# A change to a kernel

A Trainium2 kernel in Tile. Each change is traced through the code before it is run; then its result is given, and at the end why.

## The inputs

From the reference program:

~~~python
kernel_name = 'mk_cond_seq_d4_seqx_r2_1ec00c'
~~~

The reference program's inputs, by name, type and shape:

~~~text
x: float32 [8, 512, 512]
condB_dt: float32 [8]
itok_B_34_63: int32 [8]
fside_Bx16xSxS_0: float32 [8, 16, 512, 512]
itok_B_0_7: int32 [8]
condB_safetyscore: float32 [8]
mask_Bx1xSxS_bk0: bool [8, 1, 512, 512]
L0_cond_A_grid: float32 [2, 512, 512]
L0_cond_B_grid: float32 [3, 512, 512]
L1_cond_W_ada: float32 [512, 1024]
L1_cond_b_ada: float32 [1024]
L1_cond_Wq: float32 [512, 512]
L1_cond_bq: float32 [512]
L1_cond_Wk: float32 [512, 512]
L1_cond_bk: float32 [512]
L1_cond_Wv: float32 [512, 512]
L1_cond_bv: float32 [512]
L1_cond_Wo: float32 [512, 512]
L1_cond_bo: float32 [512]
L1_cond_W1: float32 [512, 2048]
L1_cond_b1: float32 [2048]
L1_cond_W2: float32 [2048, 512]
L1_cond_b2: float32 [512]
L1_cond_g2: float32 [512]
L1_cond_beta2: float32 [512]
L2_cond_Wi: float32 [8, 512, 2048]
L2_cond_bi: float32 [8, 2048]
L2_cond_Wo: float32 [8, 2048, 512]
L2_cond_bo: float32 [8, 512]
L2_cond_gamma: float32 [8, 512]
L2_cond_beta: float32 [8, 512]
L3_cond_U: float32 [512, 32]
L3_cond_V: float32 [512, 32]
L3_cond_safety_bias: float32 [512]
L3_cond_gate_w1: float32 [128, 512]
L3_cond_gate_b1: float32 [128]
L3_cond_gate_w2: float32 [1, 128]
L3_cond_gate_b2: float32 [1]
L3_cond_resp_w: float32 [512, 32]
L3_cond_resp_b: float32 [512]
~~~

## The kernel

This version passes the check below. Parts that the changes do not touch are left out, as marked.

~~~python
import math
from contextlib import ExitStack
import numpy as np
import concourse.bass as bass
import concourse.tile as tile
from concourse import mybir
from concourse.masks import make_identity
from concourse._compat import with_exitstack
F32 = mybir.dt.float32
BF16 = mybir.dt.bfloat16
I32 = mybir.dt.int32
U8 = mybir.dt.uint8
# ... lines 13 to 15 left out
PSUM = bass.MemoryType.PSUM
NB = 8
S = 512
D = 512
P = 128
R = 4
# ... lines 22 to 29 left out
LN_EPS = 1e-5
# ... lines 31 to 33 left out
def fused_kernel(ctx: ExitStack, tc: tile.TileContext, a: dict):
    nc = tc.nc
    const = ctx.enter_context(tc.tile_pool(name="const", bufs=1))
    small = ctx.enter_context(tc.tile_pool(name="small", bufs=4))
    xp = ctx.enter_context(tc.tile_pool(name="xp", bufs=1))
    ident = const.tile([P, P], F32, name="ident")
    make_identity(nc, ident)
    mhalf = const.tile([P, R], F32, name="mhalf")
    nc.gpsimd.memset(mhalf, -0.5)
# ... lines 43 to 49 left out
        return xp.tile([P, R, D], F32, name=f"x{b}", tag=f"x{b % 4}", bufs=1)
    xt = {0: x_home(0)}
    wo8 = ctx.enter_context(tc.tile_pool(name="w8", bufs=1))
    def rstd_of(var, eps, n, tag, pin):
# ... lines 54 to 56 left out
        pin(nc.gpsimd.tensor_tensor(r, v, mhalf[:, :n], ALU.pow))
        return r
    def layernorm(dst, src, eps, tag, pin=lambda i: i):
        n = len(src)
        st = small.tile([P, n, 6], F32, name=f"{tag}_st", tag=f"{tag}_st")
        mv = small.tile([P, n, 2], F32, name=f"{tag}_mv", tag=f"{tag}_mv")
        for r in range(n):
            pin(nc.vector.bn_stats(st[:, r, :], src[r]))
            pin(nc.vector.bn_aggr(mv[:, r, :], st[:, r, :]))
        rs = rstd_of(mv[:, :, 1], eps, n, tag, pin)
        for r in range(n):
            pin(
                nc.vector.tensor_scalar(
                    dst[r], src[r], mv[:, r, 0:1], rs[:, r : r + 1], ALU.subtract, ALU.mult
# ... lines 71 to 73 left out
        xp.tile([P, KC, D], F32, name=f"wada{h}", tag=f"x{2 + h}", bufs=1) for h in range(2)
# ... lines 75 to 113 left out
    def embed(ps):
        pe = ps.tile([P, 2 * KC, NB], F32, name="pe")
# ... lines 116 to 135 left out
    dram = ctx.enter_context(tc.tile_pool(name="x1_dram", bufs=1, space=bass.MemoryType.DRAM))
# ... lines 137 to 153 left out
    grid = grid_stage(
        tc, a, const, small, dram, xt[0], mhalf, ident, load_wada, load_w, load_rows, embed,
# ... lines 156 to 164 left out
    x1d = [dram.tile([P, R, D], F32, name=f"x1d_{b}") for b in range(NB)]
    first = attention_stage(
        tc, a, small, xp, xt, x_home, x1d, grid, ident, sc1, shift, io, wo8, w, (bqk, bvc, bo),
        g2, mhalf, load_w, load_late,
    )
    mlp_stage(tc, a, small, xp, io, wo8, x1d, ident, eidx, sigs, layernorm, rstd_of, phalf, wl3, g2, b1, first)
def w8(pool, name):
    return pool.tile([P, KC, D], F32, name=name, tag="w8", bufs=4)
# ... lines 173 to 176 left out
def grid_stage(
    tc, a, const, small, dram, x, mhalf, ident, load_wada, load_w, load_rows, embed,
    embed_bias, embed_out,
):
    nc = tc.nc
    pin = tc.keep_in_program_order
# ... lines 183 to 187 left out
        pin(nc.tensor.matmul(out, lhsT=lhsT, rhs=rhs, start=start, stop=stop))
    with ExitStack() as ctx:
        cp = ctx.enter_context(tc.tile_pool(name="coef", bufs=1))
        gp = ctx.enter_context(tc.tile_pool(name="edge", bufs=1))
        ps = ctx.enter_context(tc.tile_pool(name="l0_ps", bufs=1, space=PSUM))
# ... lines 193 to 212 left out
        with tc.tile_pool(name="raw", bufs=1) as rp:
# ... lines 214 to 251 left out
            for i in range(4):
                pec = ps.tile([N, 3, W + 2], F32, name=f"pec_{i}", tag="pec", bufs=2)
# ... lines 254 to 267 left out
        acc = [ps.tile([P, D], F32, name=f"l0_{r}") for r in range(R)]
        def add(rows, side=0, sign=0, first=False, last=False):
            for r in (0, 3, 1, 2):
                o = r + side
                turn = 1 + o // R if o in (-1, R) else 1
                mm(acc[r], zi[:, sign, turn : turn + P], rows(o % R), first, last)
# ... lines 274 to 280 left out
        hg = ps.tile([P, 2, 2, 3], F32, name="hg")
        for i in range(2):
            for k, (r, turn) in enumerate(((R - 1, 0), (0, 2))):
                mm(
                    hg[:, k, i, :], zi[:, 0, turn : turn + P],
# ... lines 286 to 408 left out
        pe = embed(ps)
        embed_bias()
        pin(nc.vector.tensor_scalar(dth, dth, 0.5, None, ALU.mult))
        st = small.tile([P, R, 6], F32, name="ln0_st", tag="ln0_st", bufs=1)
        mv = small.tile([P, R, 2], F32, name="ln0_mv", tag="ln0_mv", bufs=1)
# ... lines 414 to 432 left out
        def stats(r):
            pin(nc.vector.bn_stats(st[:, r, :], x[:, r, :]))
            pin(nc.vector.bn_aggr(mv[:, r, :], st[:, r, :]))
# ... lines 436 to 439 left out
        rs = small.tile([P, R], F32, name="ln0_r", tag="ln0_r", bufs=1)
        pin(nc.vector.tensor_scalar(rs, mv[:, :, 1], LN_EPS, None, ALU.add))
        pin(nc.gpsimd.tensor_tensor(rs, rs, mhalf, ALU.pow))
        for r in range(R):
            pin(
                nc.vector.tensor_scalar(
                    x[:, r, :], x[:, r, :], mv[:, r, 0:1], rs[:, r : r + 1], ALU.subtract, ALU.mult
# ... lines 447 to 449 left out
    return dict(coefs=coefs, gab=gab, gte=gte, dth=dth, xed=xed)
def attention_stage(
    tc, a, small, xp, xt, x_home, x1d, grid, ident, sc1, shift, io, wo8, w, rows,
    g2, mhalf, load_w, load_late,
):
    nc = tc.nc
    with ExitStack() as ctx:
        wp = ctx.enter_context(tc.tile_pool(name="aw", bufs=1, reuse_waits="tile"))
        pp = ctx.enter_context(tc.tile_pool(name="ap", bufs=2, reuse_waits="tile"))
        ps = ctx.enter_context(tc.tile_pool(name="a_ps", bufs=1, space=PSUM, reuse_waits="tile"))
        pin = tc.keep_in_program_order
# ... lines 461 to 466 left out
        def add_bv():
            pb = ps.tile([P, D], F32, name="pb", tag="m")
# ... lines 469 to 483 left out
        def x1_in(b, c):
            tag, bufs = ("tr", 2) if b or c < 2 else (f"s{c}", 1)
            tr = ps.tile([P, R, P], F32, name=f"xtr_{b}_{c}", tag=tag, bufs=bufs)
            for r in range(R):
                tp(tr[:, r, :], xt[b][:, r, c * P : (c + 1) * P])
            t = io.tile([P, S], F32, name=f"x1_{b}_{c}", tag="x1", bufs=4)
            tv, trv = t.rearrange("f (p r) -> f p r", r=R), tr.rearrange("f r p -> f p r")
            g, h = sc1[:, c, b : b + 1], shift[:, c, b : b + 1]
            if c % 2:
                pin(nc.scalar.activation(tv, trv, AF.Identity, bias=h, scale=g))
            else:
                pin(nc.vector.tensor_scalar(tv, trv, g, h, ALU.mult, ALU.add))
            x1s[b, c] = t
        def x1_back(b, r):
            tr = ps.tile([P, KC, P], F32, name=f"xb_{b}_{r}", tag="tr", bufs=2)
            for c in range(KC):
                tp(tr[:, c, :], x1s[b, c][:, r::R])
            pin(
                nc.vector.tensor_tensor(
                    xt[b][:, r, :], tr.rearrange("p c f -> p (c f)"), bo, ALU.add
# ... lines 504 to 510 left out
        def q_block(b, c, tag="m"):
            pr = ps.tile([P, S], F32, name=f"pq_{b}_{c}", tag=tag)
            half = block(
                pr, lambda k: w["Wq"][:, k, c * P : (c + 1) * P], lambda k: x1s[b, k]
            )
            yield half(0)
            yield half(1)
            t = pp.tile([P, S], F32, name=f"qt_{b}_{c}", tag="qt")
            pin(
                nc.vector.tensor_scalar(
                    t.rearrange("f (r p) -> f r p", r=R), pr.rearrange("f (p r) -> f r p", r=R),
                    bqk[:, 0, c : c + 1], QSCALE, ALU.add, ALU.mult,
                )
            )
            qs[b, c] = t
        def k_block(b, c, tag="m", turn=None):
            pr = ps.tile([P, S], F32, name=f"pk_{b}_{c}", tag=tag)
            for k in range(KC):
                mm(
                    pr, w["Wk"][:, k, c * P : (c + 1) * P], x1s[b, k], k == 0, k == KC - 1
                )
                if k == 1 or k == (2 if turn else 3):
                    yield
                if turn and k == 2:
                    turn(0)
                    turn(1)
            t = pp.tile([P, S], F32, name=f"kt_{b}_{c}", tag="kt")
            pin(nc.scalar.activation(t, pr, AF.Identity, bias=bqk[:, 1, c : c + 1]))
            ks[b, c] = t
            if turn:
                turn(2)
                turn(3)
        def v_block(b, m, tag="m", bufs=1):
            pr = ps.tile([P, D], F32, name=f"pv_{b}_{m}", tag=tag, bufs=bufs)
            half = block(
                pr,
                lambda k: x1s[b, k][:, m * P : (m + 1) * P],
                lambda k: w["Wv"][:, k, :],
            )
            yield half(0)
            yield half(1)
            t = io.tile([P, D], F32, name=f"v_{b}_{m}", tag=f"v{m}", bufs=2)
            pin(nc.scalar.copy(t, pr))
            vs[b, m] = t
        def o_block(b, r, tag="m"):
            o = ps.tile([P, D], F32, name=f"o_{b}_{r}", tag=tag)
            half = block(
                o, lambda k: cts[b, k][:, r * P : (r + 1) * P], lambda k: w["Wo"][:, k, :]
            )
            yield half(0)
            yield half(1)
            pin(nc.vector.tensor_tensor(xt[b][:, r, :], o, xt[b][:, r, :], ALU.add))
        gs = {}
        L, M = slice(0, D - 1), slice(1, D)
        def gv(out, x, y, op):
            pin(nc.vector.tensor_tensor(out, x, y, op))
            gs["last"] = out[:, 0, 0:1] if len(out.shape) == 3 else out[:, 0:1]
        def coef(n, key, p):
            if key == "e":
                t = xt[n][:, 2 * p : 2 * p + 2, :]
            else:
                tag, bufs = ("gq", 2) if key == "q" else ("gc", 3)
                t = pp.tile([P, 2, D], F32, name=f"g{key}_{n}_{p}", tag=tag, bufs=bufs)
            rows, o = grid["coefs"][key], 2 * p
            if key == "g":
                rows = rows[2 : S + 2, :]
            elif key == "q" and p == 2:
# ... lines 578 to 581 left out
            gs[n, key, p] = t
        def grid_f(n):
# ... lines 584 to 588 left out
                pin(nc.sync.dma_start(f[o : o + m, R + 1, :], rows[o + 1 : o + 1 + m, 0, :]))
            pin(nc.sync.dma_start(f[0:1, 0, :], rows[0:1, 0, :]))
            pin(nc.sync.dma_start(f[P - 1 : P, R + 1, :], rows[P - 1 : P, R - 1, :]))
            gs[n, "f"] = f
        def grid_loads(n, j):
            if j == -2:
                xt[n] = x_home(n)
                grid_f(n)
            for k, key, p in (
                (-2, "q", 0), (-2, "q", 1), (-1, "e", 0), (-1, "c", 0), (1, "g", 0), (2, "a", 0),
                (4, "b", 0), (4, "q", 2), (6, "e", 1), (7, "c", 1), (8, "g", 1), (9, "a", 1),
                (10, "b", 1),
            ):
                if j == k:
                    coef(n, key, p)
        def grid_gate(i):
            t = gs.pop("last", None)
            if t is not None:
                g = small.tile([P, 1], F32, name=f"gate_{i}", tag="gate", bufs=2)
                pin(nc.gpsimd.tensor_tensor(g, t, t, ALU.add))
        def grid_ghosts(n):
            f = gs[n, "f"]
            m1 = small.tile([P, R, 2, 4], F32, name=f"m1_{n}", tag="gm1", bufs=1)
            m2 = small.tile([P, R + 2, 2, 3], F32, name=f"m2_{n}", tag="gm2", bufs=1)
            def times(out, x, y):
                pin(nc.vector.tensor_tensor(out, x, y, ALU.mult))
            for i in range(2):
                o = 508 * i
                times(m1[:, :, i, :], grid["gab"][:, :, i, :], f[:, 1 : R + 1, o : o + 4])
                o = 509 * i
                times(m2[:, :, i, :], grid["gte"][:, :, i, :], f[:, :, o : o + 3])
            e1 = small.tile([P, R, 2], F32, name=f"e1_{n}", tag="ge1", bufs=2)
            e2 = small.tile([P, R + 2, 2], F32, name=f"e2_{n}", tag="ge2", bufs=1)
            pin(nc.vector.tensor_reduce(e1, m1, AX.X, ALU.add))
            pin(nc.vector.tensor_reduce(e2, m2, AX.X, ALU.add))
            gv(e1, e1, e2[:, 2 : R + 2, :], ALU.add)
            gv(e1, e1, e2[:, 0:R, :], ALU.subtract)
            gs[n, "ghost"] = e1
        def grid_op(n, op):
            key, p = op[0], int(op[1])
            f = gs[n, "f"]
            rows = slice(2 * p, 2 * p + 2)
            e = xt[n][:, rows, :] if p < 2 else None
            if key == "q":
                t = gs[n, "q", p]
                gv(t, t, f[:, rows, :], ALU.mult)
            elif key in "egcab":
                o = 2 * p + dict(e=0, g=2).get(key, 1)
                t = gs[n, key, p]
                gv(t, t, f[:, o : o + 2, :], ALU.mult)
            elif key == "w":
                t = gs[n, "q", p]
                gv(t, gs[n, "q", p + 1], t, ALU.subtract)
            elif key in "CG":
                gv(e, e, gs.pop((n, key.lower(), p)), ALU.add)
            elif key == "+":
                gv(e[:, :, L], e[:, :, L], gs[n, "q", p][:, :, M], ALU.add)
            elif key == "-":
                gv(e[:, :, M], e[:, :, M], gs.pop((n, "q", p))[:, :, L], ALU.subtract)
            elif key == "A":
                gv(e[:, :, M], e[:, :, M], gs.pop((n, "a", p))[:, :, L], ALU.add)
            elif key == "B":
                gv(e[:, :, L], e[:, :, L], gs.pop((n, "b", p))[:, :, M], ALU.add)
            elif key == "x":
                ends = e[:, :, 0 : D : D - 1]
                gv(ends, ends, gs[n, "ghost"][:, rows, :], ALU.add)
                pin(
                    nc.vector.scalar_tensor_tensor(
                        e, e, grid["dth"][:, n : n + 1], f[:, 2 * p + 1 : 2 * p + 3, :],
                        ALU.mult, ALU.add,
                    )
                )
                gs["last"] = e[:, 0, 0:1]
                pin(nc.scalar.activation(e, e, AF.Relu))
                x, k = ((xt[n][0:1, 0, :], n), (xt[n][P - 1 : P, R - 1, :], NB + n))[p]
                pin(nc.scalar.dma_start(x, grid["xed"][k : k + 1, :]))
            elif key == "s":
                st = small.tile([P, 2, 6], F32, name=f"gst_{n}_{p}", tag="gst", bufs=2)
                mv = small.tile([P, 2, 2], F32, name=f"gmv_{n}_{p}", tag="gmv", bufs=2)
                rs = small.tile([P, 2], F32, name=f"grs_{n}_{p}", tag="grs", bufs=2)
# ... lines 669 to 675 stand in the diff
                sh = small.tile([P, 2], F32, name=f"gsh_{n}_{p}", tag="gsh", bufs=2)
                pin(
                    nc.vector.scalar_tensor_tensor(sh, mv[:, :, 0], -1.0, rs, ALU.mult, ALU.mult)
                )
                for r in range(2):
                    pin(
                        nc.scalar.activation(
                            e[:, r, :], e[:, r, :], AF.Identity, bias=sh[:, r : r + 1],
                            scale=rs[:, r : r + 1],
                        )
                    )
        GRID = {
            0: "q0 q1", 1: "e0 | w0", 2: "c0 hh C0", 3: "+0", 4: "-0 g0", 5: "G0 |", 6: "a0 A0",
            7: "b0 B0", 8: "x0 q2", 9: "e1 | w1 c1", 10: "C1 +1", 11: "-1 g1", 12: "G1 s0",
            13: "a1 | n0 A1 b1", 14: "B1 x1", 15: "s1", 16: "n1",
        }
        def grid_sums(n, j, late=True, early=True):
            ops = GRID.get(j, "")
            if "|" in ops and not (late and early):
                ops = ops.split("|")[late]
            elif not late:
                ops = ""
            for op in ops.replace("|", "").split():
                if op == "hh":
                    grid_ghosts(n)
                else:
# ... lines 702 to 708 stand in the diff
                j = i - (16 * (n - 1) - 8)
                if -2 <= j <= 16:
                    f(n, j)
        head, h0, hT0, wi0 = {}, {}, {}, {}
        def head_load(t):
# ... lines 714 to 721 stand in the diff
            st = small.tile([P, R, 6], F32, name="h0_st", tag="h0_st", bufs=1)
            mv = small.tile([P, R, 2], F32, name="h0_mv", tag="h0_mv", bufs=1)
# ... lines 724 to 743 stand in the diff
                    h0[r], head["x"][:, r, :], AF.Identity, bias=head["sh"][:, r : r + 1],
                    scale=rs[:, r : r + 1],
                )
# ... lines 747 to 753 stand in the diff
                nc.vector.tensor_scalar(
                    hT0[c], tr.rearrange("f r p -> f (r p)"), g2[:, 0, c : c + 1],
                    g2[:, 1, c : c + 1], ALU.mult, ALU.add,
                )
            )
        def grid_early(j):
            grid_sums(1, j)
            grid_loads(1, j)
        def fill(b, t):
            n = b + 1
            jobs = []
            if b == 0:
                if t == 0:
                    homes = (("m", 1), ("tr", 2), ("tr", 2), ("ctx", 1))
                    for m in range(4):
                        jobs.append(v_block(0, m, *homes[m]))
                        jobs.append(grid_early(j) for j in (m + 3,))
                    jobs.append(grid_early(7) for _ in range(1))
                    jobs.append(mask_out(0, r) for r in (2, 3))
                elif t == 2:
                    jobs.append(add_bv() for _ in range(1))
                elif t in (3, 4, 6, 7):
                    jobs.append(x1_back(0, (3, 4, 6, 7).index(t)) for _ in range(1))
            if t in (0, 4, 8):
                jobs.append(q_block(b, t // 4 + 1))
# ... lines 779 to 788 stand in the diff
                    jobs.append(k_block(n, 0))
                else:
                    jobs.append(v_block(n, (10, 12, 14, 15).index(t)))
            if n < NB:
                if t in (11, 12, 13, 14):
                    jobs.append(x1_back(n, t - 11) for _ in range(1))
                if t >= 12:
                    jobs.append(load_mask(n, t - 12) for _ in range(1))
            elif t == 8:
                jobs.append(head_stats() for _ in range(1))
            elif t in (10, 11):
                jobs.append(head_norm(r) for r in (2 * t - 20, 2 * t - 19))
            elif t >= 12:
                jobs.append(head_turn(t - 12) for _ in range(1))
            for j in jobs:
                yield from j
        bias, ss, sums = {}, {}, {}
        pts, ctxs = {}, {}
        def load_bias(b, c, r):
            for u in range(2):
                hp = 2 * c + u
                bt = pp.tile([P, 2, S], F32, name=f"bt_{b}_{r}_{hp}", tag="bt", bufs=8)
                pin(
                    nc.sync.dma_start(
                        bt,
                        a["bias"][b, 2 * hp : 2 * hp + 2].rearrange("h (p r) k -> r p h k", r=R)[r],
                    )
                )
                bias[b, c, r, u] = bt
        def add_mask(b, c, r):
            for u in range(2):
                bt = bias[b, c, r, u]
                pin(
                    nc.gpsimd.tensor_tensor(
                        bt, bt, mask[b, r][:, None, :].to_broadcast([P, 2, S]), ALU.add
                    )
                )
        def scores(b, c, r):
            for i in range(4):
                s = ps.tile([P, S], F32, name=f"s_{b}_{c}_{r}_{i}", tag=f"s{i}")
                o = i * HD
                mm(
                    s, qs[b, c][o : o + HD, r * P : (r + 1) * P], ks[b, c][o : o + HD, :],
                    True, True,
                )
                ss[i] = s
            sums[b, c, r] = pp.tile([P, 4], F32, name=f"sums_{b}_{c}_{r}", tag="sums", bufs=8)
        def softmax(b, c, r, u):
            bt = bias[b, c, r, u]
            for i in range(2):
                h = 2 * u + i
                mn = small.tile([P, 1], F32, name=f"mn_{b}_{c}_{r}_{h}", tag=f"mn{h}")
                pin(
                    nc.vector.tensor_tensor_reduce(
                        bt[:, i, :], ss[h], bt[:, i, :], -1.0, 3.0e38, ALU.add, ALU.min, mn
                    )
                )
                pin(
                    nc.scalar.activation(
                        bt[:, i, :], bt[:, i, :], AF.Exp, bias=mn, scale=-1.0,
                        accum_out=sums[b, c, r][:, h : h + 1],
                    )
                )
        def turned(b, c, r, u):
            bt = bias.pop((b, c, r, u))
            for i in range(2):
                h = 2 * u + i
                if r % 2 == 0:
                    pts[b, c, r // 2, h] = pp.tile(
                        [P, KC, 2, P], F32, name=f"pt_{b}_{c}_{r}_{h}", tag=f"pt{h}", bufs=1
                    )
                pt = pts[b, c, r // 2, h]
# ... lines 861 to 867 stand in the diff
        def values(b, c, g):
            if g == 0:
                ctxs[b, c] = ps.tile([P, R, P], F32, name=f"ctx_{b}_{c}", tag="ctx")
            cx = ctxs[b, c]
            p4 = [pts.pop((b, c, g, i)) for i in range(4)]
            for k in range(KC):
                for i in range(4):
                    h = 4 * c + i
                    mm(
                        cx[i * HD : (i + 1) * HD, 2 * g : 2 * g + 2, :],
                        vs[b, k][:, h * HD : (h + 1) * HD], p4[i][:, k, :, :],
                        k == 0, k == KC - 1,
                    )
        def inverse(b, c, r):
            rs = small.tile([P, 4], F32, name=f"rs_{b}_{c}_{r}", tag="rs")
            pin(nc.vector.reciprocal(rs, sums.pop((b, c, r))))
            rw = pp.tile([P, 4, HD], F32, name=f"rw_{b}_{c}_{r}", tag="rw", bufs=4)
            pin(nc.scalar.copy(rw, rs[:, :, None].to_broadcast([P, 4, HD])))
            sums["w", b, c, r] = rw
        def divide(b, c):
            rb = ps.tile([P, R, P], F32, name=f"rb_{b}_{c}", tag="tr", bufs=2)
            for r in range(R):
                tp(rb[:, r, :], sums.pop(("w", b, c, r)).rearrange("p h d -> p (h d)"))
            rbs = pp.tile([P, S], F32, name=f"rbs_{b}_{c}", tag="rbs", bufs=1)
            pin(nc.scalar.copy(rbs, rb.rearrange("f r p -> f (r p)")))
            ct = pp.tile([P, S], F32, name=f"ct_{b}_{c}", tag="ct", bufs=5)
            pin(
                nc.vector.tensor_tensor(
                    ct, ctxs.pop((b, c)).rearrange("f r p -> f (r p)"), rbs, ALU.mult
                )
            )
            cts[b, c] = ct
        def drain(jobs):
            for _ in jobs:
                pass
        units = [(b, c, r) for b in range(NB) for c in range(KC) for r in range(R)]
        n = len(units)
        mask_in(0, 0)
        grid_loads(1, -2)
        load_bias(*units[0])
        load_w("Wv")
        grid_loads(1, -1)
        mask_in(0, 1)
        load_bias(*units[1])
        load_w("Wo")
        for c in range(KC):
            x1_in(0, c)
        grid_early(0)
        mask_out(0, 0)
        pin(nc.scalar.copy(bvr, bvc[:, :, None].to_broadcast([P, KC, P])))
        add_mask(*units[0])
        drain(q_block(0, 0))
        grid_early(1)
        drain(k_block(0, 0, "ctx"))
        mask_out(0, 1)
        load_bias(*units[2])
        mask_in(0, 2)
        mask_in(0, 3)
        load_late()
        grid_early(2)
        scores(*units[0])
        for i in range(n + 2):
            now = units[i] if i < n else None
            old = units[i - 1] if 1 <= i <= n else None
            two = units[i - 2] if i >= 2 else None
            jobs = fill(now[0], 4 * now[1] + now[2]) if now else iter(())
            grid_gate(i)
            if i + 1 < n:
                add_mask(*units[i + 1])
            grid_step(i - 1, grid_pow)
            pair = two and two[2] % 2 == 1
            if pair:
                values(two[0], two[1], two[2] // 2)
            for u in range(2):
                if old:
                    turned(*old, u)
                if now:
                    softmax(*now, u)
                next(jobs, None)
            drain(jobs)
            split = pair and two[2] == R - 1
            if split:
                grid_step(i, lambda n, j: grid_sums(n, j, late=False))
                divide(two[0], two[1])
            if old:
# ... lines 953 to 962 stand in the diff
                scores(*units[i + 1])
        for r in range(R):
            drain(o_block(NB - 1, r, ("m", "s0", "s1", "s2")[r]))
        nc.sync.dma_start(x1d[NB - 1], xt[NB - 1])
        head_load(16)
        return wi0, head["x"], hT0
def mlp_stage(tc, a, small, xp, io, wo8, x1d, ident, eidx, sigs, layernorm, rstd_of, phalf, wl3, g2, b1, first):
    nc = tc.nc
    H = 256
    NG = 4
    pin = tc.keep_in_program_order
    with ExitStack() as ctx:
        wp = ctx.enter_context(tc.tile_pool(name="fw", bufs=1, reuse_waits="tile"))
        ap = ctx.enter_context(tc.tile_pool(name="fa", bufs=2, reuse_waits="tile"))
        ps = ctx.enter_context(tc.tile_pool(name="f_ps", bufs=2, space=PSUM, reuse_waits="tile"))
        dp = ctx.enter_context(tc.tile_pool(name="x2_dram", bufs=1, space=bass.MemoryType.DRAM))
        x2d = [dp.tile([P, R, D], F32, name=f"x2d_{b}") for b in range(NB)]
        def mm(out, lhsT, rhs, start, stop):
            pin(nc.tensor.matmul(out, lhsT=lhsT, rhs=rhs, start=start, stop=stop))
        def tp(out, src, idn=ident):
            pin(nc.tensor.transpose(out, src, idn))
        def add(out, x, y, op=ALU.add):
            pin(nc.vector.tensor_tensor(out, x, y, op))
        def gadd(out, x, y, op=ALU.add):
            pin(nc.gpsimd.tensor_tensor(out, x, y, op))
        def quad(t, i, j):
            return t[:, 2 * i : 2 * i + 2, H * j : H * j + H]
        n = 2 * RK
        sb = ap.tile([P, D], F32, name="sb", tag="gamma")
        qm = ap.tile([n, D], F32, name="qm", tag="gamma")
        below = wp.tile([n, RK], F32, name="below")
        qbs = {}
        def square(src, other, tag):
            junk = ap.tile([n, D], F32, name=f"junk_{tag}", tag="tmp", bufs=4)
            s = small.tile([n, 1], F32, name=f"{tag}_s", tag=f"{tag}_s")
            pin(nc.vector.tensor_tensor_reduce(junk, src, other, 1.0, 0.0, ALU.mult, ALU.add, s))
            return s
        def inverse_norm(n2):
            d = small.tile([n, 1], F32, name="gs_d", tag="gs_d")
            pin(nc.gpsimd.tensor_tensor(d, n2, phalf[:n], ALU.pow))
            pin(nc.vector.tensor_scalar(d, d, GS_EPS, None, ALU.add))
            r = small.tile([n, 1], F32, name="gs_r", tag="gs_r")
            pin(nc.vector.reciprocal(r, d))
            return r
        def gs_a(i):
            qb = ap.tile([n, D], F32, name=f"qb_{i}", tag="beta", bufs=2)
            for o in (0, RK):
                pin(
                    nc.gpsimd.dma_start(
                        qb[o : o + RK, :], qm[o + i : o + i + 1, None, :].to_broadcast([1, RK, D])
                    )
                )
            qbs[i] = qb
        def gs_b(i):
            qb = qbs.pop(i)
            n2 = square(qb, qb, "gn")
            dot = square(qm, qb, "gd")
            r = inverse_norm(n2)
            al = small.tile([n, 1], F32, name=f"al_{i}", tag="gs_al")
            pin(nc.vector.tensor_scalar(al, dot, r, r, ALU.mult, ALU.mult))
            pin(nc.vector.tensor_tensor(al, al, below[:, i : i + 1], ALU.mult))
            pin(nc.vector.scalar_tensor_tensor(qm, qb, al, qm, ALU.mult, ALU.add))
            if i + 1 < RK:
                gs_a(i + 1)
        lr = {}
        def low_rank(part):
            if part == 0:
                r = inverse_norm(square(qm, qm, "gn"))
                pin(nc.vector.tensor_scalar(qm, qm, r, None, ALU.mult))
            elif part == 1:
                tr = ps.tile([P, KC, n], F32, name="qtr", tag="tr")
                for c in range(KC):
                    tp(tr[:, c, :], qm[:, c * P : (c + 1) * P], ident[:n, :n])
                lr["qd"] = ap.tile([P, KC, n], F32, name="qd", tag="beta", bufs=2)
                pin(nc.vector.tensor_copy(lr["qd"], tr))
            elif part == 2:
                qd = lr["qd"]
                pg = ps.tile([RK, RK], F32, name="pg", tag="tr")
                for c in range(KC):
                    mm(pg, qd[:, c, RK:n], qd[:, c, RK:n], c == 0, c == KC - 1)
                lr["g"] = small.tile([RK, RK], F32, name="gram", tag="gram", bufs=1)
                pin(nc.vector.tensor_copy(lr["g"], pg))
            elif part == 3:
                ph = ps.tile([RK, RK], F32, name="ph", tag="tr")
# ... lines 1047 to 1049 left out
            else:
                pw = ps.tile([P, KC, RK], F32, name="pw", tag="tr")
# ... lines 1052 to 1119 left out
        def load_extra(q):
# ... lines 1121 to 1124 left out
            for n_, bufs in (("bo_e", 1), ("gamma", 2), ("beta", 2)):
                t = ap.tile([P, D], F32, name=f"{n_}_{q}", tag=n_, bufs=bufs)
                nc.sync.dma_start(t, a[n_][one, :].to_broadcast([P, D]))
                rows.append(t)
# ... lines 1129 to 1134 left out
        def load_x(q):
            xs[q] = w8(wo8, f"x_{q}")
            nc.sync.dma_start(xs[q], x1d[q] if q < NB else x2d[q - NB])
# ... lines 1138 to 1141 left out
        def norm(q):
            h = [ap.tile([P, D], F32, name=f"h_{q}_{r}", tag="tmp", bufs=4) for r in range(R)]
            st = small.tile([P, R, 6], F32, name=f"ln1_st_{q}", tag="ln1_st")
            mv = small.tile([P, R, 2], F32, name=f"ln1_mv_{q}", tag="ln1_mv")
            for r in range(R):
                pin(nc.vector.bn_stats(st[:, r, :], xs[q][:, r, :]))
                pin(nc.vector.bn_aggr(mv[:, r, :], st[:, r, :]))
            rs = rstd_of(mv[:, :, 1], LN_EPS, R, "ln1", pin)
            sh = small.tile([P, R], F32, name=f"ln1_s_{q}", tag="ln1_s")
            pin(
                nc.vector.scalar_tensor_tensor(sh, mv[:, :, 0], -1.0, rs, ALU.mult, ALU.mult)
            )
            for r in range(R):
                pin(
                    nc.scalar.activation(
                        h[r], xs[q][:, r, :], AF.Identity, bias=sh[:, r : r + 1],
                        scale=rs[:, r : r + 1],
# ... lines 1159 to 1161 left out
        def turn(q, c):
            t = io.tile([P, S], F32, name=f"bt_{q}_{c}", tag="x1", bufs=4)
            tr = ps.tile([P, R, P], F32, name=f"btr_{q}_{c}", tag="tr")
            for r in range(R):
                src = hs[q][r] if q < NB else xs[q][:, r, :]
                tp(tr[:, r, :], src[:, c * P : (c + 1) * P])
            trv = tr.rearrange("f r p -> f (r p)")
# ... lines 1169 to 1220 left out
        def run(q, hooks):
# ... lines 1222 to 1234 left out
            for g in range(NG):
# ... lines 1236 to 1249 left out
                for m, (an, bn) in enumerate(L1):
                    go(7 * g + m)
                    A, B = wss[q, g][an], tbs[q][bn]
                    u = ps.tile([P, 2, H], F32, name=f"u_{q}_{g}_{m}", tag="u", bufs=6)
# ... lines 1254 to 1259 left out
                    p.append(u)
# ... lines 1261 to 1263 left out
                    elif m == 1:
                        add(out[0, 0], p[1], u1)
                    elif m == 2:
# ... lines 1267 to 1270 left out
                    elif m == 3:
                        u3 = ap.tile([P, 2, H], F32, name=f"u3_{q}_{g}", tag="tmp", bufs=4)
                        add(u3, p[3], u2)
                    elif m == 4:
                        add(out[1, 1], p[4], u3)
                        add(u2, p[4], u2)
                    elif m == 5:
                        add(out[1, 0], p[5], u3)
                        gelu(1)
                    elif m == 6:
# ... lines 1281 to 1284 left out
            def second(s, A, B, each=None):
                y = ps.tile([P, 2, H], F32, name=f"y_{q}_{s}", tag="u", bufs=6)
# ... lines 1287 to 1337 left out
        def tail_norm(q, rows):
            if q not in outs:
                outs[q] = dict(
# ... lines 1341 to 1352 left out
        def tail_turn(q, rows, cs):
            cols = extra[q][2]
            t = outs[q]
            if cs[0] == 0:
                t["sum"] = small.tile([P, KC], F32, name=f"pool_{q}_{rows[0]}", tag="pool")
                t["pooled"].append(t["sum"])
                t["ys"] = {}
            n_ = len(rows)
            for c in cs:
                tr = ps.tile([P, n_, P], F32, name=f"ytr_{q}_{rows[0]}_{c}", tag="tr")
                for i, r in enumerate(rows):
                    tp(tr[:, i, :], xs[q][:, r, c * P : (c + 1) * P])
                y = ap.tile([P, n_, P], F32, name=f"yT_{q}_{rows[0]}_{c}", tag="tmp", bufs=4)
                pin(
                    nc.scalar.activation(
                        y, tr, AF.Identity, bias=cols[:, 1, c : c + 1],
# ... lines 1369 to 1372 left out
        def tail_feats(q, rows):
            ys = outs[q]["ys"]
            pf = ps.tile([P, P], F32, name=f"pf_{q}_{rows[0]}", tag="tr")
# ... lines 1376 to 1383 left out
        def gate(q):
# ... lines 1385 to 1387 left out
            pg = ps.tile([P, 1], F32, name=f"pg_{q}", tag="tr")
# ... lines 1389 to 1394 left out
        def strength(q):
            pz = ps.tile([P, 1], F32, name=f"pz_{q}", tag="tr")
            mm(pz, gw2, outs[q]["h1"], True, True)
            st = small.tile([P, 1], F32, name=f"st_{q}", tag="st")
            pin(nc.scalar.activation(st, pz, AF.Sigmoid, bias=gb2))
            add(st, st, sigs[:, q - NB : q - NB + 1], ALU.mult)
            outs[q]["st"] = st
        def add_beta(q):
            x, st, beta = xs[q], outs[q]["st"], extra[q][1][2]
            pin(nc.vector.scalar_tensor_tensor(beta, rb, st, beta, ALU.mult, ALU.add))
            gadd(x, x, beta[:, None, :].to_broadcast([P, R, D]))
        def tail_sum(q, r):
            last = q == NQ - 1
            ft, m = outs[q]["ft"], slice(r * RK, (r + 1) * RK)
            po = outs[q]["po", r] = ps.tile(
# ... lines 1410 to 1414 left out
        def tail_add(q, r):
            x, t = xs[q], outs[q]
            pin(
                nc.vector.scalar_tensor_tensor(
                    x[:, r, :], t["po", r], t["st"], x[:, r, :], ALU.mult, ALU.add
# ... lines 1420 to 1426 left out
        def at(hooks, s, f, *args):
            hooks.setdefault(s, []).append(lambda: f(*args))
# ... lines 1429 to 1434 left out
        for q in range(NQ):
            hooks = {}
            nx = q + 1 if q + 1 < NQ else None
            at(hooks, 0, load_wo, q)
            if nx:
                if nx >= NB:
                    at(hooks, 45, load_extra, nx)
                at(hooks, 2, load_x, nx)
                for g in range(NG):
                    at(hooks, 7 * (g + 1), load_wi, nx, g)
            if 1 <= q <= NB:
                at(hooks, 4, lambda q=q: nc.sync.dma_start(x2d[q - 1], xs[q - 1]))
            at(hooks, 2 if q else 26, add_row, q)
            at(hooks, 7, w_quads, q, 2, gadd)
            at(hooks, 14, w_quads, q, 3, gadd)
            for g in range(NG):
                at(hooks, 18 + 2 * g, t13, q, g)
            if nx:
                if nx < NB:
                    at(hooks, 33, norm, nx)
                for c in range(KC):
                    at(hooks, 41 + 2 * c, turn, nx, c)
                at(hooks, 50, b_quads, nx)
                at(hooks, 46, w_quads, nx, 0, gadd)
                at(hooks, 50, w_quads, nx, 1, gadd)
            if q < NB:
                for i, s in enumerate((4, 18, 30, 53) if q else (18, 24, 30, 53)):
                    at(hooks, s, gs_b, 4 * q + i)
            if q == 0:
                at(hooks, 8, gs_a, 0)
                at(hooks, 10, load_constants)
                at(hooks, 38, constants)
            if q == NB:
                for i, s in enumerate((5, 11, 14, 16, 20)):
                    at(hooks, s, low_rank, i)
            elif q > NB:
                every = range(R)
                o = q - 1
                at(hooks, 8, tail_norm, o, every)
                for c in range(KC):
                    at(hooks, 29 + 2 * c, tail_turn, o, every, [c])
                at(hooks, 37, tail_gamma, o, every)
                at(hooks, 38, tail_feats, o, every)
                at(hooks, 39, gate, o)
                at(hooks, 41, strength, o)
                at(hooks, 42, add_beta, o)
                for r in range(R):
                    at(hooks, 45, tail_sum, o, r)
                    at(hooks, (47, 48, 49, 51)[r], tail_add, o, r)
            if q == NQ - 1:
                half = range(0, 2)
                at(hooks, 49, tail_norm, q, half)
                for c in range(KC):
                    at(hooks, 51 + c, tail_turn, q, half, [c])
                at(hooks, 55, tail_feats, q, half)
                at(hooks, 55, tail_gamma, q, half)
# ... lines 1491 to 1495 left out
        pg = ps.tile([P, 1], F32, name=f"pg_{q}", tag="u", bufs=6)
# ... lines 1497 to 1500 left out
        pf = ps.tile([P, P], F32, name=f"pf_{q}_2", tag="u", bufs=6)
# ... lines 1502 to 1538 left out
def lay_out(i):
# ... lines 1540 to 1543 left out
    for A_, B_ in ((A, B), (A[:, ::-1], B[:, ::-1])):
        sides.append(np.concatenate([A_[0, :3], B_[0, :4], B_[2, :3], A_[1, :1], B_[1, :1]]))
# ... lines 1546 to 1598 left out
~~~

## The check

Each version is built for the chip and then run in the instruction-level simulator with its race detector on. The run must end, and the outputs must be finite and agree with the reference within bounds. A version can fail by a data race, a semaphore race, a deadlock, NaN or inf, wrong values, a read of memory that it has not written, or a refusal by the build. The simulator fills memory that was never written with NaN and refuses most reads of bytes that still belong to an earlier tile. Tile gives a tile its slot at its first write; tiles of one tag take their slots in the order in which the code first writes them, while other ready work may be reordered; a deadlock over slots is found when the kernel is built.

## Change 1, to the kernel above

~~~diff
--- before.py
+++ after.py
@@ -669,7 +669,6 @@
                 for r in range(2):
                     pin(nc.vector.bn_stats(st[:, r, :], e[:, r, :]))
                     pin(nc.vector.bn_aggr(mv[:, r, :], st[:, r, :]))
-                pin(nc.vector.tensor_scalar(rs, mv[:, :, 1], LN_EPS, None, ALU.add))
                 gs[n, "st"] = mv, rs
             elif key == "n":
                 mv, rs = gs[n, "st"]
@@ -702,7 +701,8 @@
                     grid_op(n, op)
         def grid_pow(n, j):
             if j in (12, 15):
-                rs = gs[n, "st"][1]
+                mv, rs = gs[n, "st"]
+                pin(nc.gpsimd.tensor_scalar(rs, mv[:, :, 1], LN_EPS, None, ALU.add))
                 pin(nc.gpsimd.tensor_tensor(rs, rs, mhalf[:, 0:2], ALU.pow))
         def grid_step(i, f):
             for n in range(1, NB):
@@ -714,8 +714,8 @@
             if t == 1:
                 head["x"] = w8(wo8, "x_0")
                 nc.sync.dma_start(head["x"], x1d[0])
-            if t in (3, 5, 11, 16):
-                g = (3, 5, 11, 16).index(t)
+            if t in (3, 5, 12, 16):
+                g = (3, 5, 12, 16).index(t)
                 wi0[g] = xp.tile([P, KC, D], F32, name=f"w1_{g}", tag=f"x{g}", bufs=1)
                 load_w1(nc, wi0[g], a, g)
         def head_stats():
@@ -724,20 +724,15 @@
             for r in range(R):
                 pin(nc.vector.bn_stats(st[:, r, :], head["x"][:, r, :]))
                 pin(nc.vector.bn_aggr(mv[:, r, :], st[:, r, :]))
-            v = small.tile([P, R], F32, name="h0_v", tag="h0_v", bufs=1)
-            pin(nc.vector.tensor_scalar(v, mv[:, :, 1], LN_EPS, None, ALU.add))
             rs = small.tile([P, R], F32, name="h0_r", tag="h0_r", bufs=1)
-            pin(nc.gpsimd.tensor_tensor(rs, v, mhalf, ALU.pow))
-            head["mv"], head["rs"] = mv, rs
+            pin(nc.gpsimd.tensor_scalar(rs, mv[:, :, 1], LN_EPS, None, ALU.add))
+            pin(nc.gpsimd.tensor_tensor(rs, rs, mhalf, ALU.pow))
+            sh = small.tile([P, R], F32, name="h0_s", tag="h0_s", bufs=1)
+            pin(nc.gpsimd.tensor_tensor(sh, mv[:, :, 0], rs, ALU.mult))
+            pin(nc.gpsimd.tensor_scalar(sh, sh, -1.0, None, ALU.mult))
+            head["rs"], head["sh"] = rs, sh
         def head_norm(r):
-            mv, rs = head["mv"], head["rs"]
-            if r == 0:
-                head["sh"] = small.tile([P, R], F32, name="h0_s", tag="h0_s", bufs=1)
-                pin(
-                    nc.vector.scalar_tensor_tensor(
-                        head["sh"], mv[:, :, 0], -1.0, rs, ALU.mult, ALU.mult
-                    )
-                )
+            rs = head["rs"]
             h0[r] = io.tile([P, D], F32, name=f"h0_{r}", tag=f"v{r}", bufs=2)
             pin(
                 nc.scalar.activation(
@@ -747,7 +742,7 @@
             )
         def head_turn(c):
             hT0[c] = io.tile([P, S], F32, name=f"hT0_{c}", tag="x1", bufs=4)
-            tr = ps.tile([P, R, P], F32, name=f"h0tr_{c}", tag="tr", bufs=2)
+            tr = ps.tile([P, R, P], F32, name=f"h0tr_{c}", tag="m")
             for r in range(R):
                 tp(tr[:, r, :], h0[r][:, c * P : (c + 1) * P])
             pin(
@@ -779,10 +774,13 @@
             elif t in (1, 5, 9):
                 turn = (lambda c: x1_in(n, c)) if t == 9 and n < NB else None
                 jobs.append(k_block(b, t // 4 + 1, turn=turn))
-            elif t in (2, 3, 6, 7):
+            elif t in (2, 3, 6, 7) and n < NB:
                 if b:
                     jobs.append(o_block(b - 1, (2, 3, 6, 7).index(t)))
-            elif n < NB:
+            elif n == NB:
+                if t in (2, 6, 10, 11):
+                    jobs.append(o_block(b - 1, (2, 6, 10, 11).index(t)))
+            else:
                 if t == 11:
                     jobs.append(q_block(n, 0))
                 elif t == 13:
@@ -861,7 +859,8 @@
                 tr = ps.tile([P, KC, P], F32, name=f"tr_{b}_{c}_{r}_{h}", tag="tr", bufs=2)
                 for k in range(KC):
                     tp(tr[:, k, :], bt[:, i, k * P : (k + 1) * P])
-                if i == 0 and not (u == 0 and 4 * c + r in (1, 3, 5, 7, 15)):
+                t = 4 * c + r
+                if i == 0 and not (u == 0 and (t in (1, 3, 4, 5, 7, 9, 15) or (b == 0 and t < 8))):
                     pin(nc.vector.tensor_copy(pt[:, :, r % 2, :], tr))
                 else:
                     pin(nc.scalar.copy(pt[:, :, r % 2, :], tr))
@@ -953,10 +952,10 @@
                 inverse(*old)
             if i + 3 < n:
                 load_bias(*units[i + 3])
+            if now and now[0] and now[1:] == ((2, 1) if now[0] < NB - 1 else (3, 0)):
+                nc.sync.dma_start(x1d[now[0] - 1], xt[now[0] - 1])
             if now and now[0] == NB - 1:
                 head_load(4 * now[1] + now[2])
-            if now and now[0] and now[1:] == (2, 1):
-                nc.sync.dma_start(x1d[now[0] - 1], xt[now[0] - 1])
             grid_step(i, lambda n, j: grid_sums(n, j, early=not split))
             grid_step(i, grid_loads)
             if i + 1 < n:
~~~

### Trace

1. The diff, hunk by hunk.
 - `grid_op` "s": the VectorE add of `LN_EPS` into `rs` (tag "grs", [P,2]) goes.
 - `grid_pow`: the same add is put on GpSimd, before the pow.
 - `head_load`: the third weight load moves from t=11 to t=12 (tag "x2").
 - `head_stats` / `head_norm`: tile `h0_v` goes; `rs` and `sh` are now both computed on GpSimd in `head_stats`.
 - `head_turn`: the PSUM tile moves from tag "tr" (2 bufs) to tag "m".
 - `fill`: for b=7 the four `o_block(6, r)` move from t=2,3,6,7 to t=2,6,10,11.
 - `turned`: more u=0 copies go to ScalarE.
 - Main loop: the store of `xt[6]` moves from (2,1) to (3,0), and every store now precedes `head_load`.

2. `rs` in the grid. Who writes it before the pow? "s0" is at j=12 and "s1" at j=15. `grid_step(i - 1, grid_pow)` runs j=12 one trip later, at the top of the trip, before `grid_sums` reaches "n0" at j=13; likewise 15 comes before "n1" at 16. The order is bn_aggr (VectorE), add (GpSimd), pow (GpSimd), then `sh` (VectorE). `mv, rs = gs[n, "st"]` unpacks the pair stored as `gs[n, "st"] = mv, rs`. At pow for j=12, "s1" has not yet overwritten the key. Both GpSimd operands are in SBUF, so the ban on PSUM is respected. The add and pow are same-lane Pool instructions and Tile supplies the semaphores. This closes.

3. Head statistics. `rs` is [P,4], and `mv[:, :, 1]` is written by four `bn_aggr` calls before the add. `sh` = mean * rs, then * -1.0, equals the former `scalar_tensor_tensor`. `head["sh"]` is set at t=8 and read by `head_norm` at t=10,11. `head["mv"]` has no remaining printed reader: `head_norm` now starts with `rs = head["rs"]`. All operands are SBUF. This closes.

4. Is the "x2" slot free for `w1_2`? For b=7, `x2` holds `xt[6]` (6 % 4 = 2). Its last `o_block` writer is at t=11, within `drain(jobs)`. At t=12, `now[1:] == (3, 0)` issues the store `x1d[6] <- xt[6]`, and then `head_load(12)` allocates `w1_2`. Store precedes load in the code, so the load waits only on earlier accesses. For g=0 and g=1 the slots held `xt[4]` and `xt[5]`, stored while b was 5 and 6. For g=3, `head_load(16)` follows the store of `xt[7]`. This closes.

5. `head_turn` in tag "m". It runs at t=12..15 for b=7. Within those trips neither `o_block` nor the `q_block`/`k_block` calls (t=0,4,8 and 1,5,9) is queued. Each tile is evacuated by the VectorE `tensor_scalar` following its transposes. [P,4,128] fp32 is 2 KiB, one bank, the same as the other "m" tiles. The final `o_block(7, 0)` uses "m" after the loop. This closes.

6. The moved `o_block` calls and what they read. `o_block(6, r)` takes `cts[b, k][:, r * P : (r + 1) * P]` with `w["Wo"][:, k, :]`. It sums over the context chunks k=0..3, so every call reads `cts[6,0]`. These tiles are `pp.tile(..., tag="ct", bufs=5)`, first written in `divide`. When does each `divide` run? It needs `split`, i.e. `two[2] == R - 1` with `two = units[i - 2]`. In terms of t within b=7:
 - t=1: two=(6,3,3), writes `ct_6_3`, the 28th ct tile, index 27.
 - t=5: two=(7,0,3), writes `ct_7_0`, index 28.
 - t=9: two=(7,1,3), writes `ct_7_1`, index 29.
 - t=13: two=(7,2,3), writes `ct_7_2`, index 30.

7. Are five slots enough? After t=5 the slots hold ct_6_0, 6_1, 6_2, 6_3 and 7_0: all five. `ct_7_1` (29) needs the slot of index 24, `ct_6_0`. Before the change the readers of `ct_6_0` were `o_block(6, r)` at t=2,3,6,7, all earlier than t=9. For b<7 they still are. For b=7 the new branch queues r=2 at t=10 and r=3 at t=11. Does the elif chain reach it? t=10 and 11 are in none of (0,4,8), (1,5,9), (2,3,6,7), and `elif n == NB` holds with n=8. So two readers of `ct_6_0` follow the first write of `ct_7_1` in the code.

8. Could the scheduler run those readers first? `divide` at t=9 pins its multiply on VectorE: `pin(nc.vector.tensor_tensor(ct, ctxs.pop((b, c))...))`. That instruction cannot start until `ct_6_0` is released, which needs the matmuls of `o_block(6,3)`. Later VectorE work stays behind it by the pin, including `softmax(7,2,2)` at t=10, which produces `mn` and the shifted `bt`. ScalarE's Exp reads those, and `turned(7,2,2)` at t=11 transposes the Exp result on TensorE through `tp`.

9. The position of `o_block(6,3)` on TensorE at t=11: `turned(*old, 0)`, `softmax`, then `next(jobs, None)`, whose first job is this `o_block`. Its matmuls therefore stand behind the t=11 transposes of unit t=10. `tp` has its definition in left-out lines, so its pin is not visible. Is the cycle dependent on that? A second edge exists without it: `o_block(6,2)` and `o_block(6,3)` both use the single-slot tag "m" (`ps` has bufs=1). `o_6_3` must wait for `o_6_2` to be evacuated by `pin(nc.vector.tensor_tensor(xt[b][:, r, :], o, xt[b][:, r, :], ALU.add))`. That VectorE add stands at t=10, after the blocked t=9 multiply. Cycle: `ct_7_1` write -> release of `ct_6_0` -> `o_block(6,3)` matmul -> slot "m" -> VectorE add for r=2 -> `ct_7_1` write. All of it rests on printed lines.

10. `turned` remainder. The copies that move to ScalarE are PSUM to SBUF with the same shapes, [P,4,128]; `t` is local and always assigned before its use. For b=0, t<8 the u=0,i=0 copies at t=0, 2, 4 and 6 shift; only the engine changes. This closes.

11. Weighing. The GpSimd statistics, the "x2" reuse and the "m" turns hold. The `ct` ring falls short by one: at t=9 of b=7 a sixth live tile is asked of five slots, with readers left at t=10 and 11. The circle goes through pinned VectorE order and the one "m" slot, so no schedule escapes it. It should be found over slots when the kernel is built, before any value is computed. The forecast is a deadlock.

Verdict before the run: it deadlocks (chance of passing: 3 in 100).

### Result

The version deadlocked.

~~~text
DeadlockException: Deadlock detected!
Tile w1_2_11225 (needed by I-11226, InstDMACopy from kernel.py::174) is waiting for a slot of tag 'x2' of pool 'xp' (bufs=1); all of that tag's slots are held by x6_6708.
Tile w1_3_11527 (needed by I-11528, InstDMACopy from kernel.py::174) is waiting for a slot of tag 'x3' of pool 'xp' (bufs=1); all of that tag's slots are held by x7_8101.
Tile wi_1_0_11656 (needed by I-11657, InstDMACopy from kernel.py::174) is waiting for a slot of tag 'x0' of pool 'xp' (bufs=1); all of that tag's slots are held by w1_0_10548.
Tile wi_1_1_11732 (needed by I-11733, InstDMACopy from kernel.py::174) is waiting for a slot of tag 'x1' of pool 'xp' (bufs=1); all of that tag's slots are held by w1_1_10703.
Tile ct_7_1_11001 (needed by I-11002, InstTensorTensor from kernel.py::894) is waiting for a slot of tag 'ct' of pool 'ap' (bufs=5); all of that tag's slots are held by ct_6_0_9410, ct_6_1_9762, ct_6_2_10087, ct_6_3_10399, ct_7_0_10693.
Tile x_3_12753 (needed by I-12754, InstDMACopy from kernel.py::1136) is waiting for a slot of tag 'w8' of pool 'w8' (bufs=4); all of that tag's slots are held by Wo_489, x_0_10409, x_1_11616, x_2_12194.
Tile bt_7_1_7_11074 (needed by I-11075, InstDMACopy from kernel.py::810) is waiting for a slot of tag 'bt' of pool 'ap' (bufs=8); all of that tag's slots are held by bt_7_0_6_11007, bt_7_0_7_11009, bt_7_1_5_10764, bt_7_1_6_11072, bt_7_2_4_10838, bt_7_2_5_10840, bt_7_3_4_10916, bt_7_3_5_10918.
Tile tr_7_2_1_2_11043 (needed by I-11044, InstMatmult from kernel.py::464) is waiting for a slot of tag 'tr' of pool 'a_ps' (bufs=2); all of that tag's slots are held by tr_7_2_1_0_11022, tr_7_2_1_1_11028.
If the tiles on a line above must be live at the same time, raise bufs= for their tag or give some of them another tag.
  line 1594, in kernel: with tile.TileContext(nc) as tc:
~~~

## Trying a fix

Steps 6 to 10 found it. The message has `ct_7_1` waiting while `ct_6_0`, 6_1, 6_2, 6_3 and `ct_7_0` hold all five "ct" slots, because `o_block(6, 2)` and `o_block(6, 3)` now stand at t=10 and 11. A sixth home is needed; "gc" lies idle by then.

~~~diff
--- before.py
+++ after.py
@@ -890,5 +890,6 @@
             rbs = pp.tile([P, S], F32, name=f"rbs_{b}_{c}", tag="rbs", bufs=1)
             pin(nc.scalar.copy(rbs, rb.rearrange("f r p -> f (r p)")))
-            ct = pp.tile([P, S], F32, name=f"ct_{b}_{c}", tag="ct", bufs=5)
+            tag, bufs = ("gc", 3) if (b, c) == (NB - 1, 1) else ("ct", 5)
+            ct = pp.tile([P, S], F32, name=f"ct_{b}_{c}", tag=tag, bufs=bufs)
             pin(
                 nc.vector.tensor_tensor(
~~~

The last "gc" read is "B1" of n=7 at i=102; `ct_7_1` is written at i=121 and fits a [P,2,D] slot, so SBUF does not grow. `ct_7_2` at t=13 then takes the slot of `ct_6_0`, and `ct_7_3` that of `ct_6_1`, both after the readers at t=11. The moved stores and turns keep their order. What remains is a second fault behind the build failure, such as the GpSimd statistics, which never ran. Chance of passing: 86 in 100.

The patched version passed the check.

The run confirms that `ct_7_1` can live in "gc" with the `o_block` calls still at t=2, 6, 10 and 11, and the GpSimd statistics now run and agree; the patched version was not run on a chip. The patch cures the fault, and no part of the change is given up. Tags "gc" and "ct" are now tied together: moving the use of a grid tile of tag "gc" to i=121 or later needs a fresh count. Raising "ct" to six slots was not tried. The try counts one step too many: steps 6 to 9 found the fault, and step 10 is about the copies of `turned`.

## Why change 1 failed

The check's text gives half the rule: a tile gets its slot at its first write. The message shows the other half: the slot stays held by the older tile, here `ct_6_0`, whose readers are still to come. Before the change `o_block(6, r)` ran at t=2, 3, 6 and 7, so the last reader of the oldest chunk came before the write at t=9.

The trace in hindsight. The forecast was right, and by the true cause. Steps 6 and 7 decided it, and their counts hold. Step 8 and the first half of step 9 follow TensorE order through t=11; the message shows a transpose already waiting at t=10, on `tr_7_2_1_2`. By the printed order, the two "tr" slots wait for ScalarE copies that stand behind the copy in `inverse` of t=9, and that copy needs a reciprocal pinned after the blocked multiply. The trace did not name this earlier closure. Step 9 says "All of it rests on printed lines", but `mm` and `block` of this stage are left out as well as `tp`; the "m" slot argument needs the block's matmuls to write `o`, which is likely. The failing build made no program, so it left steps 2, 3, 4, 5 and 10 untested; the patched version ran with those lines unchanged and passed.

To carry over. When a consumer job is moved later in a pipelined loop, list the trips at which its input ring is written and check that every reader of the oldest tile comes before the write that reuses its slot, or needs nothing that is held behind that write.
